# A change to a kernel

A Trainium2 kernel in raw Bass. Each change is traced through the code before it is run; then its result is given, and at the end why.

## The inputs

From the reference program:

~~~python
kernel_name = 'mk_vit_tower_d1_tok_img1024_r4_cdf952'
~~~

The reference program's inputs, by name, type and shape:

~~~text
x: float32 [16, 3, 256, 256]
L0_tok_scharr: float32 [2, 1, 3, 3]
L0_attn_W_dq: float32 [256, 64]
L0_attn_W_uq: float32 [64, 256]
L0_attn_W_dkv: float32 [256, 64]
L0_attn_W_uk: float32 [64, 256]
L0_attn_W_uv: float32 [64, 256]
L0_attn_W_o: float32 [256, 256]
L0_ffn_weight: float32 [256, 256]
~~~

## The kernel

This version passes the check below. Parts that the changes do not touch are left out, as marked.

~~~python
import concourse.bass as bass
from concourse import mybir
from contextlib import ExitStack
F32 = mybir.dt.float32
BF16 = mybir.dt.bfloat16
ALU = mybir.AluOpType
ACT = mybir.ActivationFunctionType
AX = mybir.AxisListType
P = 128
IMAGES = 16
CH = 3
S = 256
D = 256
T = S // P
DC = 64
H = 16
DK = D // H
GRAY = (0.2989, 0.587, 0.114)
EPS = 1e-5
TAPS = 3
FILTERS = 2
RB = 32
NB = S // RB
# ... lines 24 to 27 left out
W2 = D + 2
PARTS = 3
SLOTS = 2 * PARTS
SLOTS_OF_PART = (slice(0, 5, 4), slice(1, 6, 4), slice(2, 4))
PRODUCTS = 6
FROM_Q = ((0, 0), (1, 0), (0, 2))
FROM_K = ((4, 1), (4, 1), (3, 1))
OPERAND_LOADS = len(FROM_Q) + len(FROM_K)
KQ = PRODUCTS * DK
KM = KQ + PARTS
G = 4
NG = H // G
HALF = H // T
VW = 32
NQ = S // VW
MASK = -3.0e38
SCALE = DK ** -0.5
FIRST = -4
LAST = IMAGES + 2
H_RING = 5
# ... lines 48 to 53 stand in the diff
    return min(max(n + 1, 0), IMAGES)
def head_of(g, i):
    return (g // 2) * HALF + g % 2 + 2 * i
def need(engine, semaphore, count):
    if count > 0:
        engine.wait_ge(semaphore, count)
def build(nc, x, scharr, w_dq, w_uq, w_dkv, w_uk, w_uv, w_o, w_ffn, out):
    gray_dram = nc.dram_tensor("gray_padded", [IMAGES, S + 2, W2], F32, kind="Internal").ap()
    parts_dram = nc.dram_tensor("qk_parts", [IMAGES, SLOTS, T, P, S], BF16, kind="Internal").ap()
    with ExitStack() as ctx:
        def sb(name, shape, dt=F32):
            return ctx.enter_context(nc.sbuf_tensor(name, shape, dt))
        def sem(name):
            return ctx.enter_context(nc.semaphore(name))
        ident = sb("ident", [P, P])
        ident_bf = sb("ident_bf", [P, P], BF16)
        mask_qk = sb("mask_qk", [P, G, P], BF16)
        mask_kq = sb("mask_kq", [P, 2, P], BF16)
        ones = sb("ones", [PARTS * HALF, 2 * S], BF16)
        cap_kq = sb("cap_kq", [P, P])
        band = sb("band", [P, FILTERS, RB])
        w_c = sb("w_c", [P, T, 2 * DC])
        w_qk = sb("w_qk", [P, T, DK, HALF])
        w_v = sb("w_v", [P, D])
        w_out = sb("w_out", [P, T, D])
        w_sign = sb("w_sign", [P, T, D])
        power = sb("power", [P, T])
# ... lines 81 to 84 left out
        first = sb("first", [P, 1])
        raw_qk = sb("raw_qk", [P, D])
        raw_w = sb("raw_w", [P, T, D])
        above = sb("above", [P, T, D])
        signs = sb("signs", [P, T, D])
        x_sb = sb("x_sb", [P, 2, CH, T, D])
        gray = sb("gray", [P, 2, T, W2])
        rows = sb("rows", [P, 2, NB, D])
        edge = sb("edge", [P, T, FILTERS, D])
        h_ring = sb("h_ring", [P, H_RING, T, D])
        stats = sb("stats", [P, T, 6])
        mv = sb("mv", [P, T, 2])
        var = sb("var", [P, T])
        less = sb("less", [P, T])
        rstd = sb("rstd", [P, T])
        shift = sb("shift", [P, T])
# ... lines 101 to 103 left out
        parts = sb("parts", [P, 2, SLOTS, T, S], BF16)
        rest = sb("rest", [P, 2, T, S])
        q_st = sb("q_st", [P, ST_RING, T, HALF, S], BF16)
        k_st = sb("k_st", [P, ST_RING, T, HALF, S], BF16)
# ... lines 108 to 127 left out
        bank = ctx.enter_context(nc.psum_tensor("bank", [P, 8, 512], F32))
# ... lines 129 to 139 left out
        ps_z = bank[:, 7, :].rearrange("p (t d) -> p t d", t=T)
        ps_y = bank[:, 7, :].rearrange("p (t d) -> p t d", t=T)
        ps_qk = [bank[:, 7 - i, :].rearrange("p (t s) -> p t s", t=T) for i in range(2)]
        ps_w = bank[:, 7, :].rearrange("p (c o) -> p c o", c=T)
# ... lines 144 to 146 left out
        ones_in = sem("ones_in")
        ffn_in = sem("ffn_in")
        up_in = sem("up_in")
        weights_in = sem("weights_in")
# ... lines 151 to 160 left out
        signed = sem("signed")
        turned = sem("turned")
        up_ready = sem("up_ready")
        sign_ready = sem("sign_ready")
# ... lines 165 to 168 left out
        parts_out = [sem(f"parts_out{i}") for i in range(2)]
        third_out = [sem(f"third_out{i}") for i in range(2)]
        st_in = [[sem(f"st_in{s}{h}") for h in range(T)] for s in range(ST_RING)]
        row_in = [sem(f"row_in{h}") for h in range(2)]
# ... lines 173 to 182 stand in the diff
        less_done = sem("less_done")
        rstd_done = sem("rstd_done")
        shift_done = sem("shift_done")
        xn_done = sem("xn_done")
# ... lines 187 to 189 left out
        c_copied = sem("c_copied")
        qk_done = sem("qk_done")
        v_done = sem("v_done")
# ... lines 193 to 200 stand in the diff
        max_lo_done = sem("max_lo_done")
        cut = [sem(f"cut{i}") for i in range(4)]
        mt_done = sem("mt_done")
# ... lines 204 to 214 left out
        proj_done = sem("proj_done")
# ... lines 216 to 229 left out
        def _(sp):
            def load_x(n):
                need(sp, gray_done, upto(n - 2))
                sp.dma_start(x_sb[:, n % 2, :, :, :],
                             x[n:n + 1].rearrange("a c (t p) w -> p (a c) t w", p=P)
                             ).then_inc(x_in[n % 2], 16)
            def store_gray(n):
                need(sp, gray_done, n + 1)
                if n < 2:
                    sp.wait_ge(bordered, 1)
                sp.dma_start(gray_dram[n:n + 1, 1:S + 1, :].rearrange("a (t p) w -> p (a t) w", p=P),
                             gray[:, n % 2, :, :]).then_inc(gray_out[n % 2], 16)
            def load_rows(n):
                image = n * ((S + 2) * W2)
                need(sp, filters_done, T * upto(n - 2))
                need(sp, gray_out[n % 2], 16 * (n // 2 + 1))
                if n < 2:
                    sp.wait_ge(edges_out, 32)
                for dx in range(TAPS):
                    sp.dma_start(rows[dx * RB:(dx + 1) * RB, n % 2, :, :],
                                 bass.AP(gray_dram.tensor, image + dx, [[W2, RB], [RB * W2, NB], [1, D]])
                                 ).then_inc(rows_in[n % 2], 16)
                for r in range(RI - RB):
                    sp.dma_start(rows[FOOT + r * TAPS:FOOT + (r + 1) * TAPS, n % 2, :, :],
                                 bass.AP(gray_dram.tensor, image + (RB + r) * W2,
                                         [[1, TAPS], [RB * W2, NB], [1, D]])
                                 ).then_inc(rows_in[n % 2], 16)
            def store_slots(n, slots, done):
                sp.dma_start(parts_dram[n:n + 1, slots].rearrange("a c t p s -> p (a c t) s"),
                             parts[:, n % 2, slots, :, :].rearrange("p c t s -> p (c t) s")).then_inc(done, 16)
            def store_parts(n):
                sp.wait_ge(part1_done, n + 1)
                for slots in (slice(0, 2), slice(4, 6)):
                    store_slots(n, slots, parts_out[n % 2])
# ... lines 264 to 276 stand in the diff
                                     ).then_inc(st_in[n % ST_RING][hf], 16)
            def store_z(n):
                need(sp, z_done, n + 1)
                sp.dma_start(out[n:n + 1].rearrange("a (t p) d -> p (a t) d", p=P),
                             z[:, n % 2, :, :]).then_inc(z_out[n % 2], 16)
            def load_taps():
                sp.dma_start(taps_row[:, :, :, :].rearrange("p f y x -> p (f y x)"),
                             bass.AP(scharr.tensor, scharr.offset, [[0, FOOT], [1, FILTERS * TAPS * TAPS]])
                             ).then_inc(taps_in, 16)
                for r in range(RI - RB):
                    sp.dma_start(taps[FOOT + r * TAPS:FOOT + (r + 1) * TAPS, :, :].unsqueeze(3),
# ... lines 288 to 300 stand in the diff
            def set_ones():
                sp.wait_ge(ones_drawn, 1)
                for s in range(ST_RING):
                    sp.dma_start(k_st[KQ:KM, s, :, :, :].rearrange("p t h s -> p (t h s)"),
                                 ones[:, :]).then_inc(ones_in, 16)
            load_x(0)
            load_taps()
            sp.wait_ge(zeroed, 1)
# ... lines 309 to 339 stand in the diff
        def _(pool):
            def draw_diagonals():
# ... lines 342 to 355 left out
            def draw_masks():
                pool.wait_ge(cleared, 7)
                for m in (ident, ident_bf):
                    pool.affine_select(out=m[:, :], in_=m[:, :], compare_op=ALU.not_equal, fill=1.0, base=0,
                                       pattern=[[-1, P]], channel_multiplier=1).then_inc(drawn, 1)
                pool.affine_select(out=mask_qk[:, :, :], in_=mask_qk[:, :, :], compare_op=ALU.is_ge, fill=MASK,
# ... lines 362 to 366 left out
            def sum_edges(n):
                pool.wait_ge(abs_done, T * (n + 1))
                need(pool, y_done, upto(n - H_RING))
# ... lines 370 to 375 stand in the diff
                pool.tensor_scalar(var[:, :], mv[:, :, 1], EPS, None, ALU.add).then_inc(var_done, 1)
                pool.tensor_scalar(less[:, :], mv[:, :, 0], -1.0, None, ALU.mult).then_inc(less_done, 1)
# ... lines 378 to 384 stand in the diff
                need(pool, yn_done, T * n)
                pool.tensor_scalar(var2[:, :], mv2[:, :, 1], EPS, None, ALU.add).then_inc(var2_done, 1)
                pool.tensor_scalar(less2[:, :], mv2[:, :, 0], -1.0, None, ALU.mult).then_inc(less2_done, 1)
                pool.wait_ge(var2_done, n + 1)
                pool.tensor_tensor(rstd2[:, :], var2[:, :], power[:, :], ALU.pow).then_inc(rstd2_done, 1)
                pool.wait_ge(rstd2_done, n + 1)
                pool.wait_ge(less2_done, n + 1)
                pool.tensor_tensor(shift2[:, :], less2[:, :], rstd2[:, :], ALU.mult).then_inc(shift2_done, 1)
            def third_part(n):
                pool.wait_ge(part1_done, n + 1)
                pool.tensor_tensor(parts[:, n % 2, SLOTS_OF_PART[2], :, :], rest[:, :, :, :],
                                   parts[:, n % 2, SLOTS_OF_PART[1], :, :],
                                   ALU.subtract).then_inc(part2_done, 1)
            def cut_max(n, hf):
                k = 2 * n + hf + 1
                half = top[:, :, hf, :, :].rearrange("p t i x -> p t (i x)")
                pool.wait_ge(max_hi_done, NG * n + 2 * hf + 2)
                pool.wait_ge(max_lo_done, NG * n + 2 * hf + 2)
# ... lines 403 to 405 left out
                pool.tensor_tensor(top_rest[:, :, :], half, top_parts[:, :, 0, :],
                                   ALU.subtract).then_inc(cut[1], 1)
                pool.wait_ge(cut[1], k)
                pool.tensor_copy(top_parts[:, :, 1, :], top_rest[:, :, :]).then_inc(cut[2], 1)
# ... lines 410 to 415 stand in the diff
                need(pool, at_done, k - T)
                pool.tensor_tensor(attn[:, c, :, :, :].rearrange("p q x d -> p x q d"), u[:, c, :, :, 0:DK],
                                   recip[:, c, :, :].unsqueeze(3).to_broadcast([P, 2, NQ, DK]),
                                   ALU.mult).then_inc(attn_done, 1)
            pool.memset(zeros[:, :], 0.0).then_inc(zeroed, 1)
            pool.wait_ge(zeroed, 1)
            pool.memset(gray[:, :, :, 0:1], 0.0)
            pool.memset(gray[:, :, :, W2 - 1:W2], 0.0).then_inc(bordered, 1)
            pool.memset(power[:, :], -0.5).then_inc(cleared, 1)
# ... lines 425 to 429 left out
            pool.memset(ident_bf[:, :], 0.0).then_inc(cleared, 1)
            pool.memset(mask_qk[:, :, :], 0.0).then_inc(cleared, 1)
            pool.memset(mask_kq[:, :, :], 0.0).then_inc(cleared, 1)
            pool.memset(cap_kq[:, :], -MASK).then_inc(cleared, 1)
            draw_masks()
            pool.memset(ones[:, :], 1.0).then_inc(ones_drawn, 1)
# ... lines 436 to 442 stand in the diff
                    sum_edges(i + 2)
                    scale_x(i + 2)
                if live(i - 2):
# ... lines 446 to 464 stand in the diff
                    act.wait_ge(filters_done, T * n + t + 1)
                    nc.scalar.activation(edge[:, t, :, :], ps_edge[:, t, :, :], ACT.Abs).then_inc(abs_done, 1)
            def normalize_x(n):
                act.wait_ge(shift_done, n + 1)
                need(act, xt_done, n)
                for t in range(T):
                    nc.scalar.activation(xn[:, t, :], h_ring[:, n % H_RING, t, :], ACT.Identity,
                                         bias=shift[:, t:t + 1], scale=rstd[:, t:t + 1]).then_inc(xn_done, 1)
            def copy_xt(n):
                act.wait_ge(xt_done, n + 1)
                need(act, c_done, n)
                nc.scalar.copy(xn_t[:, :, :], ps_xt).then_inc(xt_copied, 1)
            def copy_c(n):
                act.wait_ge(c_done, n + 1)
                need(act, v_done, n)
                nc.scalar.copy(c_t[:, :], ps_c).then_inc(c_copied, 1)
            def first_part(n):
                need(act, parts_out[n % 2], 2 * 16 * (n // 2))
                need(act, third_out[n % 2], 16 * (n // 2))
# ... lines 484 to 489 stand in the diff
            def copy_v(n):
                act.wait_ge(v_done, n + 1)
                act.wait_ge(ones_set, 1)
                need(act, o_done, NG * upto(n - V_RING))
                nc.scalar.copy(v_ring[:, n % V_RING, :, :, 0:DK],
                               ps_v.rearrange("p t (h d) -> p t h d", d=DK)).then_inc(v_copied, 1)
            def copy_max_rows(n, hf):
                act.wait_ge(mt_done, 2 * n + hf + 1)
                need(act, row_in[0], 16 * (n + hf))
                need(act, row_in[1], 16 * n)
                nc.scalar.copy(top_rows[:, :], ps_mt[0:PARTS * HALF, 0:S]).then_inc(mt_copied, 1)
                act.wait_ge(mt_copied, 2 * n + hf + 1)
                act.dma_start(q_st[KQ:KM, n % ST_RING, hf, :, :], top_rows[:, :]).then_inc(row_in[hf], 16)
            def exp_first(n, g):
# ... lines 504 to 506 left out
                nc.scalar.activation(probs[:, g, :, 0:S], ps_k0, ACT.Exp, scale=SCALE).then_inc(exp0_done, 1)
            def exp_second(n, g):
                at = NG * n + g
                act.wait_ge(capped, at + 1)
                nc.scalar.activation(probs[:, g, :, S:S + P], ps_k1, ACT.Exp, scale=SCALE).then_inc(exp1_done, 1)
            def normalize_y(n):
                act.wait_ge(shift2_done, n + 1)
                need(act, yt_done, n)
                for t in range(T):
                    nc.scalar.activation(yn[:, t, :], y[:, n % 2, t, :], ACT.Identity,
                                         bias=shift2[:, t:t + 1], scale=rstd2[:, t:t + 1]).then_inc(yn_done, 1)
            def copy_yt(n):
                act.wait_ge(yt_done, n + 1)
                need(act, ffn_done, n)
                nc.scalar.copy(yn_t[:, :, :], ps_yt).then_inc(yt_copied, 1)
# ... lines 522 to 535 stand in the diff
                if live(i - 1):
                    copy_max_rows(i - 1, 1)
                if live(i + 1):
# ... lines 539 to 549 stand in the diff
                    exp_first(i - 1, 2)
                    exp_second(i - 1, 2)
                if live(i + 2):
# ... lines 553 to 560 stand in the diff
                if live(i + 2):
                    first_part(i + 2)
                if live(i + 3):
                    both_edges(i + 3)
# ... lines 565 to 567 left out
        def _(dve):
            def make_band():
                dve.wait_ge(taps_in, (1 + RI - RB) * 16)
                for dx in range(TAPS):
                    shift_rows = slice(dx * RB, (dx + 1) * RB)
                    nc.vector.tensor_copy(taps[shift_rows, :, :],
                                          taps_row[shift_rows, :, :, dx]).then_inc(taps_ready, 1)
                dve.wait_ge(taps_ready, TAPS)
                dve.wait_ge(drawn, 2 * TAPS)
                done = 0
                for f in range(FILTERS):
                    nc.vector.tensor_scalar(band[0:KC, f, :], diag[0:KC, 0, :], taps[0:KC, f, 0:1], None,
                                            ALU.mult).then_inc(band_step, 1)
                    done += 1
                    for dy in range(1, TAPS):
                        dve.wait_ge(band_step, done)
                        nc.vector.scalar_tensor_tensor(band[0:KC, f, :], diag[0:KC, dy, :], taps[0:KC, f, dy:dy + 1],
                                                       band[0:KC, f, :], ALU.mult, ALU.add).then_inc(band_step, 1)
                        done += 1
                dve.wait_ge(band_step, done)
                nc.vector.tensor_scalar(band[0:KC, :, :], band[0:KC, :, :], 0.5, None,
                                        ALU.mult).then_inc(band_ready, 1)
            def make_up():
                dve.wait_ge(up_in, 2 * 16)
                nc.vector.tensor_copy(w_qk[:, :, :, :],
                                      raw_qk[:, :].rearrange("p (t h d) -> p t d h", t=T, d=DK)
                                      ).then_inc(up_ready, 1)
            def make_signs():
                dve.wait_ge(ffn_in, 16)
                nc.vector.tensor_scalar(above[:, :, :], raw_w[:, :, :], 0.0, None, ALU.is_gt).then_inc(compared, 1)
                dve.wait_ge(compared, 1)
                nc.vector.scalar_tensor_tensor(signs[:, :, :], raw_w[:, :, :], 0.0, above[:, :, :],
                                               ALU.is_lt, ALU.subtract).then_inc(signed, 1)
            def copy_signs():
                dve.wait_ge(turned, 1)
                nc.vector.tensor_scalar(w_sign[:, :, :], ps_w, -1.0, None, ALU.mult).then_inc(sign_ready, 1)
            def rest_of_gray(n):
                g = gray[:, n % 2, :, 1:D + 1]
                dve.wait_ge(red_done, n + 1)
                nc.vector.scalar_tensor_tensor(g, x_sb[:, n % 2, 1, :, :], GRAY[1], g,
                                               ALU.mult, ALU.add).then_inc(green_done, 1)
                dve.wait_ge(green_done, n + 1)
                nc.vector.scalar_tensor_tensor(g, x_sb[:, n % 2, 2, :, :], GRAY[2], g,
                                               ALU.mult, ALU.add).then_inc(gray_done, 1)
            def measure_h(n):
                dve.wait_ge(h_done, n + 1)
                for t in range(T):
                    nc.vector.bn_stats(stats[:, t, :], h_ring[:, n % H_RING, t, :]).then_inc(stats_done, 1)
                need(dve, shift_done, n)
# ... lines 617 to 633 stand in the diff
                dve.wait_ge(hi_done, NG * n + g + 1)
                nc.vector.tensor_reduce(top[:, 1, g // 2, :, g % 2], ps_hi, AX.X, ALU.max,
                                        negate=True).then_inc(max_hi_done, 1)
# ... lines 637 to 649 left out
            def invert(n, c):
                dve.wait_ge(o_turned, NG * n + 2 * c + 2)
                nc.vector.reciprocal(recip[:, c, :, :], u[:, c, :, :, DK]).then_inc(recip_done, 1)
# ... lines 653 to 657 left out
            def add_y(n):
                dve.wait_ge(proj_done, n + 1)
                need(dve, yn_done, T * (n - 1))
                nc.vector.tensor_tensor(y[:, n % 2, :, :], ps_y, h_ring[:, n % H_RING, :, :],
                                        ALU.add).then_inc(y_done, 1)
            def measure_y(n):
                dve.wait_ge(y_done, n + 1)
                for t in range(T):
                    nc.vector.bn_stats(stats2[:, t, :], y[:, n % 2, t, :]).then_inc(stats2_done, 1)
                need(dve, shift2_done, n)
                for t in range(T):
                    dve.wait_ge(stats2_done, T * n + t + 1)
                    nc.vector.bn_aggr(mv2[:, t, :], stats2[:, t, :]).then_inc(mv2_done, 1)
            def add_z(n):
                dve.wait_ge(ffn_done, n + 1)
# ... lines 673 to 687 stand in the diff
                    turn_values(i - 2, 3)
                if live(i + 2):
                    measure_h(i + 2)
                if live(i):
                    max_hi(i, 0)
                if live(i - 2):
# ... lines 694 to 703 stand in the diff
                    turn_values(i - 1, 0)
                if live(i):
                    max_hi(i, 1)
# ... lines 707 to 716 stand in the diff
                    cap(i - 1, 2)
                if live(i - 1):
# ... lines 719 to 724 stand in the diff
                    max_lo(i, 2)
                if live(i - 2):
                    add_y(i - 2)
                if live(i - 1):
# ... lines 729 to 738 stand in the diff
                    max_lo(i, 3)
        @block.tensor
        def _(pe):
            two = G // 2
            def turn(dst, src, done):
                for c in range(T):
                    for t in range(T):
                        last = nc.tensor.transpose(dst[:, c, t * P:(t + 1) * P],
                                                   src[:, t, c * P:(c + 1) * P], ident[:, :])
                last.then_inc(done, 1)
# ... lines 749 to 754 left out
            def filters(n):
                pe.wait_ge(rows_in[n % 2], ROW_LOADS * 16 * (n // 2 + 1))
                need(pe, max_hi_done, NG * upto(n - 3))
                need(pe, abs_done, T * n)
# ... lines 759 to 765 left out
            def turn_x(n):
                pe.wait_ge(xn_done, T * (n + 1))
                need(pe, o_turned, NG * upto(n - 4) + (1 if live(n - 3) else 0))
                need(pe, rest_done, 2 * n)
# ... lines 770 to 788 left out
            def expand_v(n):
                pe.wait_ge(c_copied, n + 1)
                pe.wait_ge(rest_done, 2 * (n + 1))
# ... lines 792 to 795 left out
            def hi_scores(n, g):
                q = q_st[0:KQ, n % ST_RING, g // 2, :, :]
                k = k_st[0:KQ, n % ST_RING, g // 2, :, :]
                if g % 2 == 0:
                    pe.wait_ge(st_in[n % ST_RING][g // 2], OPERAND_LOADS * 16 * (n // ST_RING + 1))
# ... lines 801 to 850 left out
            def values(n, g):
                at = NG * n + g
                if g == 0:
                    pe.wait_ge(v_copied, n + 1)
# ... lines 855 to 864 left out
                for i in range(G):
                    nc.tensor.matmul(ps_o[i * VW:(i + 1) * VW, :], v_ring[:, n % V_RING, 0, head_of(g, i), :],
                                     probs[:, g, i, 0:S], start=True, stop=False, skip_group_check=True)
                for i in range(G):
                    last = nc.tensor.matmul(ps_o[i * VW:(i + 1) * VW, P:S],
                                            v_ring[:, n % V_RING, 1, head_of(g, i), :],
                                            probs[:, g, i, S:S + P], start=False, stop=True,
                                            skip_group_check=True)
                last.then_inc(o_done, 1)
            def turn_max(n, hf):
                pe.wait_ge(cut[3], 2 * n + hf + 1)
                if hf:
# ... lines 877 to 879 left out
                need(pe, mt_copied, 2 * n + hf)
                for t in range(T):
                    last = nc.tensor.transpose(ps_mt[0:PARTS * HALF, t * P:(t + 1) * P],
                                               top_parts[:, t, :, :].rearrange("p c h -> p (c h)"),
                                               ident_bf[:, :])
                last.then_inc(mt_done, 1)
            def project(n):
                pe.wait_ge(at_done, T * (n + 1))
                need(pe, z_done, upto(n - 1))
                need(pe, v_copied, upto(n + 3))
                product(ps_y, a_t[:, n % 2, :, :], w_out, proj_done)
            def turn_y(n):
                pe.wait_ge(yn_done, T * (n + 1))
                need(pe, o_turned, NG * upto(n + 1))
                need(pe, rest_done, 2 * upto(n + 4))
                turn(ps_yt, yn, yt_done)
            def feed_forward(n):
# ... lines 897 to 912 stand in the diff
                if live(i - 3):
                    turn_y(i - 3)
                if live(i - 1):
# ... lines 916 to 921 stand in the diff
                    values(i - 1, 0)
                if live(i):
                    hi_scores(i, 1)
# ... lines 925 to 934 stand in the diff
                    key_scores_first(i - 1, 2)
                    key_scores_second(i - 1, 2)
                    values(i - 1, 1)
                if live(i):
                    hi_scores(i, 2)
# ... lines 940 to 945 stand in the diff
                    pe.wait_ge(up_ready, 1)
                if live(i):
                    turn_max(i, 0)
                if i == 2:
                    pe.wait_ge(out_in, 16)
                if live(i - 2):
                    project(i - 2)
                if live(i - 1):
                    key_scores_first(i - 1, 3)
                    key_scores_second(i - 1, 3)
                    values(i - 1, 2)
# ... lines 957 to 968 stand in the diff
    import numpy as _np
    import concourse.bacc as _bacc
# ... lines 971 to 978 left out
    out = nc.dram_tensor("out_dram", (IMAGES, S, D), F32, kind="ExternalOutput").ap()
# ... lines 980 to 982 left out
~~~

## The check

Each version is built for the chip and then run in the instruction-level simulator with its race detector on. The run must end, and the outputs must be finite and agree with the reference within bounds. A version can fail by a data race, a semaphore race, a deadlock, NaN or inf, wrong values, a read of memory that it has not written, or a refusal by the build. The simulator fills memory that was never written with NaN and refuses most reads of bytes that still belong to an earlier tile. The race detector takes semaphore waits and drains, with what follows from them, as order. Queue order serves between TensorE's matmuls and transposes, except in the row-tile case below; on another engine it does not order a compute instruction's write after an earlier compute instruction's read, whatever the distance. It also counts as data races, when nothing orders them, two engines on one PSUM bank and 32-partition quadrant, reads included; two matmuls from different row tiles of one tiling mode into one bank and quadrant; and two Pool instructions in which different Q7 cores both read or both write the same 16 partitions, the cores being counted from each operand's start partition. A wait on an engine's compute instruction covers its earlier compute instructions. Most reads of SBUF or PSUM bytes last written under another tensor's name are refused, padding included.

## Change 1, to the kernel above

~~~diff
--- before.py
+++ after.py
@@ -48,6 +48,7 @@
 V_RING = 4
 ST_RING = 3
 ON_VECTOR = 2
+BY_SCALAR = 4
 def live(n):
     return 0 <= n < IMAGES
 def upto(n):
@@ -173,10 +174,12 @@
         z_out = [sem(f"z_out{s}") for s in range(2)]
         red_done = sem("red_done")
         green_done = sem("green_done")
+        scaled = sem("scaled")
         gray_done = sem("gray_done")
         filters_done = sem("filters_done")
         abs_done = sem("abs_done")
         h_done = sem("h_done")
+        top_h_done = sem("top_h_done")
         stats_done = sem("stats_done")
         mv_done = sem("mv_done")
         var_done = sem("var_done")
@@ -193,8 +196,10 @@
         v_copied = sem("v_copied")
         part0_done = sem("part0_done")
         rest_done = sem("rest_done")
+        key_part1_done = sem("key_part1_done")
         part1_done = sem("part1_done")
         part2_done = sem("part2_done")
+        key_part2_done = sem("key_part2_done")
         hi_done = sem("hi_done")
         lo_done = sem("lo_done")
         max_hi_done = sem("max_hi_done")
@@ -264,13 +269,15 @@
             def store_third(n):
                 sp.wait_ge(part2_done, n + 1)
                 store_slots(n, SLOTS_OF_PART[2], third_out[n % 2])
-            def load_operands(n, hf):
+            def load_operands(n, hf, tensors=(0, 1)):
                 slot = T * P * S
                 sp.wait_ge(parts_out[n % 2], 2 * 16 * (n // 2 + 1))
-                sp.wait_ge(third_out[n % 2], 16 * (n // 2 + 1))
                 need(sp, k1_done, NG * (n - ST_RING + 1))
                 for j in range(len(FROM_Q)):
-                    for st, (first, stride) in ((q_st, FROM_Q[j]), (k_st, FROM_K[j])):
+                    if j == 2:
+                        sp.wait_ge(third_out[n % 2], 16 * (n // 2 + 1))
+                    for i in tensors:
+                        st, (first, stride) = ((q_st, FROM_Q[j]), (k_st, FROM_K[j]))[i]
                         sp.dma_start(st[j * 2 * DK:(j + 1) * 2 * DK, n % ST_RING, hf, :, :],
                                      bass.AP(parts_dram.tensor, (n * SLOTS + first) * slot + hf * P * S,
                                              [[HALF * S, DK], [stride * slot, 2], [1, HALF * S]])
@@ -288,13 +295,6 @@
                                  bass.AP(scharr.tensor, scharr.offset,
                                          [[1, TAPS], [TAPS * TAPS, FILTERS], [TAPS, TAPS], [1, 1]]),
                                  allow_slow_non_contiguous=True).then_inc(taps_in, 16)
-            def load_projections():
-                sp.dma_start(w_c[:, :, 0:DC], w_dq.rearrange("(t p) c -> p t c", p=P)).then_inc(weights_in, 16)
-                sp.dma_start(w_c[:, :, DC:2 * DC], w_dkv.rearrange("(t p) c -> p t c", p=P)
-                             ).then_inc(weights_in, 16)
-                sp.dma_start(raw_qk[0:DC, :], w_uq).then_inc(up_in, 16)
-                sp.dma_start(raw_qk[DC:2 * DC, :], w_uk).then_inc(up_in, 16)
-                sp.dma_start(w_v[DC:2 * DC, :], w_uv).then_inc(weights_in, 16)
             def load_outputs():
                 sp.dma_start(raw_w[:, :, :], w_ffn.rearrange("(t p) i -> p t i", p=P)).then_inc(ffn_in, 16)
                 sp.dma_start(w_out[:, :, :], w_o.rearrange("(t p) n -> p t n", p=P)).then_inc(out_in, 16)
@@ -309,31 +309,46 @@
             for row in (0, S + 1):
                 sp.dma_start(gray_dram[:, row, :], zeros[:, :]).then_inc(edges_out, 16)
             load_x(1)
-            for i in range(FIRST, LAST + 1):
-                if i == -4:
-                    store_gray(0)
-                    load_rows(0)
-                    load_projections()
-                    store_gray(1)
-                    load_x(2)
-                    load_rows(1)
-                    set_ones()
+            store_gray(0)
+            load_rows(0)
+            store_gray(1)
+            load_x(2)
+            load_rows(1)
+            load_x(3)
+            store_gray(2)
+            load_rows(2)
+            store_parts(0)
+            store_third(0)
+            load_operands(0, 0, (0,))
+            load_operands(0, 1)
+            store_gray(3)
+            load_rows(3)
+            set_ones()
+            load_x(4)
+            store_parts(1)
+            store_third(1)
+            load_operands(1, 0)
+            load_operands(1, 1)
+            load_x(5)
+            load_outputs()
+            for i in range(1, LAST + 1):
+                if i == 1:
+                    store_gray(4)
+                    load_rows(4)
                 if live(i + 1):
                     store_parts(i + 1)
                     store_third(i + 1)
-                if live(i + 5) and i >= -2:
+                if live(i + 5):
                     load_x(i + 5)
                 if live(i + 1):
                     load_operands(i + 1, 0)
                     load_operands(i + 1, 1)
-                if live(i + 4) and i >= -2:
+                if live(i + 4):
                     store_gray(i + 4)
                 if live(i - 3):
                     store_z(i - 3)
-                if live(i + 4) and i >= -2:
+                if live(i + 4):
                     load_rows(i + 4)
-                if i == -1:
-                    load_outputs()
             for s in range(2):
                 sp.wait_ge(z_out[s], 16 * IMAGES // 2)
         @block.gpsimd
@@ -370,6 +385,9 @@
                 need(pool, xn_done, T * upto(n - H_RING))
                 pool.tensor_tensor(h_ring[:, n % H_RING, :, :], edge[:, :, 0, :], edge[:, :, 1, :],
                                    ALU.add).then_inc(h_done, 1)
+            def root_x(n):
+                pool.wait_ge(var_done, n + 1)
+                pool.tensor_tensor(rstd[:, :], var[:, :], power[:, :], ALU.pow).then_inc(rstd_done, 1)
             def scale_x(n):
                 pool.wait_ge(mv_done, T * (n + 1))
                 need(pool, xn_done, T * n)
@@ -378,7 +396,7 @@
                 pool.wait_ge(var_done, n + 1)
                 pool.tensor_tensor(rstd[:, :], var[:, :], power[:, :], ALU.pow).then_inc(rstd_done, 1)
                 pool.wait_ge(rstd_done, n + 1)
-                pool.wait_ge(less_done, n + 1)
+                pool.wait_ge(less_done, n + 1 - ON_VECTOR)
                 pool.tensor_tensor(shift[:, :], less[:, :], rstd[:, :], ALU.mult).then_inc(shift_done, 1)
             def scale_y(n):
                 pool.wait_ge(mv2_done, T * (n + 1))
@@ -410,6 +428,15 @@
                 pool.wait_ge(cut[2], k)
                 pool.tensor_tensor(top_parts[:, :, 2, :], top_rest[:, :, :], top_parts[:, :, 1, :],
                                    ALU.subtract).then_inc(cut[3], 1)
+            def rest_of_gray(n):
+                g = gray[:, n % 2, :, 1:D + 1]
+                k = (CH - 1) * (n - BY_SCALAR)
+                pool.wait_ge(red_done, n + 1)
+                pool.wait_ge(scaled, k + 1)
+                pool.tensor_tensor(g, x_sb[:, n % 2, 1, :, :], g, ALU.add).then_inc(green_done, 1)
+                pool.wait_ge(scaled, k + 2)
+                pool.wait_ge(green_done, n + 1)
+                pool.tensor_tensor(g, x_sb[:, n % 2, 2, :, :], g, ALU.add).then_inc(gray_done, 1)
             def normalize(n, c):
                 k = T * n + c + 1
                 pool.wait_ge(recip_done, k)
@@ -436,7 +463,9 @@
             pool.memset(v_ring[:, :, :, :, DK:VW], 1.0).then_inc(ones_set, 1)
             pool.wait_ge(drawn, 2 * TAPS + 5)
             pool.wait_ge(ones_set, 1)
-            for i in range(FIRST, LAST + 1):
+            for n in range(ON_VECTOR):
+                root_x(n)
+            for i in range(LAST + 1):
                 if live(i - 1):
                     cut_max(i - 1, 1)
                 if live(i + 2):
@@ -446,19 +475,45 @@
                     normalize(i - 2, 1)
                 if live(i + 1) and i + 1 >= ON_VECTOR:
                     third_part(i + 1)
+                if i == 1:
+                    rest_of_gray(4)
                 if live(i):
                     cut_max(i, 0)
+                if live(i + 4) and i > 0:
+                    rest_of_gray(i + 4)
                 if live(i - 1):
                     normalize(i - 1, 0)
                 if live(i - 2):
                     scale_y(i - 2)
         @block.scalar
         def _(act):
+            def load_projections():
+                act.dma_start(w_c[:, :, 0:DC], w_dq.rearrange("(t p) c -> p t c", p=P)).then_inc(weights_in, 16)
+                act.dma_start(w_c[:, :, DC:2 * DC], w_dkv.rearrange("(t p) c -> p t c", p=P)
+                             ).then_inc(weights_in, 16)
+                act.dma_start(raw_qk[0:DC, :], w_uq).then_inc(up_in, 16)
+                act.dma_start(raw_qk[DC:2 * DC, :], w_uk).then_inc(up_in, 16)
+                act.dma_start(w_v[DC:2 * DC, :], w_uv).then_inc(weights_in, 16)
+            def load_first_keys():
+                act.wait_ge(parts_out[0], 2 * 16)
+                for j in range(len(FROM_K)):
+                    if j == 2:
+                        act.wait_ge(third_out[0], 16)
+                    first, stride = FROM_K[j]
+                    act.dma_start(k_st[j * 2 * DK:(j + 1) * 2 * DK, 0, 0, :, :],
+                                  bass.AP(parts_dram.tensor, first * T * P * S,
+                                          [[HALF * S, DK], [stride * T * P * S, 2], [1, HALF * S]])
+                                  ).then_inc(st_in[0][0], 16)
             def first_gray(n):
                 act.wait_ge(x_in[n % 2], 16 * (n // 2 + 1))
                 need(act, gray_out[n % 2], 16 * (n // 2))
                 nc.scalar.activation(gray[:, n % 2, :, 1:D + 1], x_sb[:, n % 2, 0, :, :],
                                      ACT.Copy, scale=GRAY[0]).then_inc(red_done, 1)
+            def scale_colors(n):
+                first_gray(n)
+                for c in range(1, CH):
+                    nc.scalar.activation(x_sb[:, n % 2, c, :, :], x_sb[:, n % 2, c, :, :],
+                                         ACT.Copy, scale=GRAY[c]).then_inc(scaled, 1)
             def both_edges(n):
                 need(act, h_done, n)
                 for t in range(T):
@@ -484,6 +539,11 @@
                 act.wait_ge(qk_done, n + 1)
                 for i in (1, 0):
                     nc.scalar.copy(parts[:, n % 2, 4 * i, :, :], ps_qk[i]).then_inc(part0_done, 1)
+            def second_part_halves(n):
+                for k, i in enumerate((1, 0)):
+                    act.wait_ge(rest_done, 2 * n + k + 1)
+                    nc.scalar.copy(parts[:, n % 2, 1 + 4 * i, :, :], rest[:, i, :, :]
+                                   ).then_inc(part1_done if k else key_part1_done, 1)
             def second_part(n):
                 act.wait_ge(rest_done, 2 * (n + 1))
                 nc.scalar.copy(parts[:, n % 2, SLOTS_OF_PART[1], :, :], rest[:, :, :, :]).then_inc(part1_done, 1)
@@ -522,14 +582,31 @@
             act.wait_ge(warmed, 1)
             nc.scalar.activation(first[:, :], first[:, :], ACT.Copy)
             act.wait_ge(bordered, 1)
-            for i in range(FIRST, LAST + 1):
-                if i == FIRST:
-                    first_gray(0)
-                    first_gray(1)
+            first_gray(0)
+            first_gray(1)
+            load_projections()
+            both_edges(0)
+            normalize_x(0)
+            first_gray(2)
+            copy_xt(0)
+            copy_c(0)
+            first_part(0)
+            second_part_halves(0)
+            both_edges(1)
+            copy_v(0)
+            first_gray(3)
+            normalize_x(1)
+            load_first_keys()
+            copy_xt(1)
+            copy_c(1)
+            first_part(1)
+            second_part_halves(1)
+            both_edges(2)
+            for i in range(LAST + 1):
                 if live(i - 1):
                     exp_first(i - 1, 0)
                     exp_second(i - 1, 0)
-                if live(i + 1):
+                if live(i + 1) and i + 1 >= ON_VECTOR:
                     second_part(i + 1)
                 if live(i - 3):
                     copy_yt(i - 3)
@@ -539,11 +616,13 @@
                     copy_v(i + 1)
                 if live(i + 2):
                     normalize_x(i + 2)
+                if i == 1:
+                    scale_colors(4)
                 if live(i - 1):
                     exp_first(i - 1, 1)
                     exp_second(i - 1, 1)
-                if live(i + 4) and i >= 0:
-                    first_gray(i + 4)
+                if live(i + 4) and i > 0:
+                    scale_colors(i + 4)
                 if live(i + 2):
                     copy_xt(i + 2)
                 if live(i - 1):
@@ -553,8 +632,6 @@
                     copy_c(i + 2)
                 if live(i):
                     copy_max_rows(i, 0)
-                if i in (-2, -1):
-                    first_gray(i + 4)
                 if live(i - 1):
                     exp_first(i - 1, 3)
                     exp_second(i - 1, 3)
@@ -617,17 +694,34 @@
                 for t in range(T):
                     dve.wait_ge(stats_done, T * n + t + 1)
                     nc.vector.bn_aggr(mv[:, t, :], stats[:, t, :]).then_inc(mv_done, 1)
+            def sum_and_scale(n):
+                for t in range(T):
+                    dve.wait_ge(abs_done, T * n + t + 1)
+                    nc.vector.tensor_tensor(h_ring[:, n % H_RING, t, :], edge[:, t, 0, :], edge[:, t, 1, :],
+                                            ALU.add).then_inc(h_done if t else top_h_done, 1)
+                    dve.wait_ge(h_done if t else top_h_done, n + 1)
+                    nc.vector.bn_stats(stats[:, t, :], h_ring[:, n % H_RING, t, :]).then_inc(stats_done, 1)
+                need(dve, xn_done, T * n)
+                for t in range(T):
+                    dve.wait_ge(stats_done, T * n + t + 1)
+                    nc.vector.bn_aggr(mv[:, t, :], stats[:, t, :]).then_inc(mv_done, 1)
+                dve.wait_ge(mv_done, T * (n + 1))
+                nc.vector.tensor_scalar(var[:, :], mv[:, :, 1], EPS, None, ALU.add).then_inc(var_done, 1)
+                dve.wait_ge(rstd_done, n + 1)
+                nc.vector.scalar_tensor_tensor(shift[:, :], mv[:, :, 0], -1.0, rstd[:, :],
+                                               ALU.mult, ALU.mult).then_inc(shift_done, 1)
+            def third_part_halves(n):
+                for k, i in enumerate((1, 0)):
+                    dve.wait_ge(part1_done if k else key_part1_done, n + 1)
+                    nc.vector.tensor_tensor(parts[:, n % 2, 2 + i, :, :], rest[:, i, :, :],
+                                            parts[:, n % 2, 1 + 4 * i, :, :], ALU.subtract
+                                            ).then_inc(part2_done if k else key_part2_done, 1)
             def rest_of_parts(n):
                 need(dve, part2_done, n)
                 for k, i in enumerate((1, 0)):
                     dve.wait_ge(part0_done, 2 * n + k + 1)
                     nc.vector.tensor_tensor(rest[:, i, :, :], ps_qk[i], parts[:, n % 2, 4 * i, :, :],
                                             ALU.subtract).then_inc(rest_done, 1)
-            def third_part(n):
-                dve.wait_ge(part1_done, n + 1)
-                nc.vector.tensor_tensor(parts[:, n % 2, SLOTS_OF_PART[2], :, :], rest[:, :, :, :],
-                                        parts[:, n % 2, SLOTS_OF_PART[1], :, :],
-                                        ALU.subtract).then_inc(part2_done, 1)
             def max_hi(n, g):
                 if g % 2 == 0:
                     need(dve, cut[1], 2 * n - 1 + g // 2)
@@ -673,15 +767,21 @@
                 need(dve, z_out[n % 2], 16 * (n // 2))
                 nc.vector.tensor_tensor(z[:, n % 2, :, :], ps_z, y[:, n % 2, :, :], ALU.add).then_inc(z_done, 1)
             nc.vector.memset(first[:, :], 0.0).then_inc(warmed, 1)
-            for i in range(FIRST, LAST + 1):
-                if i == FIRST:
-                    rest_of_gray(0)
-                    rest_of_gray(1)
-                    make_band()
-                if live(i + 1):
+            rest_of_gray(0)
+            rest_of_gray(1)
+            make_band()
+            make_up()
+            sum_and_scale(0)
+            rest_of_gray(2)
+            rest_of_parts(0)
+            third_part_halves(0)
+            sum_and_scale(1)
+            rest_of_gray(3)
+            rest_of_parts(1)
+            third_part_halves(1)
+            for i in range(LAST + 1):
+                if live(i + 1) and i + 1 >= ON_VECTOR:
                     rest_of_parts(i + 1)
-                    if i + 1 < ON_VECTOR:
-                        third_part(i + 1)
                 if live(i - 1):
                     cap(i - 1, 0)
                 if live(i - 2):
@@ -694,10 +794,6 @@
                     invert(i - 2, 1)
                 if live(i):
                     max_lo(i, 0)
-                if i == -3:
-                    make_up()
-                if i == 1:
-                    make_signs()
                 if live(i - 1):
                     cap(i - 1, 1)
                 if live(i - 1):
@@ -707,10 +803,8 @@
                     max_lo(i, 1)
                 if live(i - 2):
                     turn_attn(i - 2, 1)
-                if i == 1:
-                    copy_signs()
-                if live(i + 4) and i >= -2:
-                    rest_of_gray(i + 4)
+                if i == 2:
+                    make_signs()
                 if live(i - 3):
                     add_z(i - 3)
                 if live(i - 1):
@@ -719,6 +813,8 @@
                     turn_values(i - 1, 1)
                 if live(i):
                     max_hi(i, 2)
+                if i == 2:
+                    copy_signs()
                 if live(i - 1):
                     invert(i - 1, 0)
                 if live(i):
@@ -729,10 +825,10 @@
                     cap(i - 1, 3)
                 if live(i - 1):
                     turn_values(i - 1, 2)
+                if live(i):
+                    max_hi(i, 3)
                 if live(i - 2):
                     measure_y(i - 2)
-                if live(i):
-                    max_hi(i, 3)
                 if live(i - 1):
                     turn_attn(i - 1, 0)
                 if live(i):
@@ -897,16 +993,20 @@
                 pe.wait_ge(yt_copied, n + 1)
                 need(pe, v_copied, upto(n + 4))
                 product(ps_z, yn_t, w_sign, ffn_done)
+            def keep_warm(count):
+                for _ in range(count):
+                    nc.tensor.matmul(bank[:, 5, :], ident_bf[:, :], mask_qk[:, :, :], start=True, stop=True)
             pe.wait_ge(drawn, 2 * TAPS + 5)
+            keep_warm(36)
             pe.wait_ge(band_ready, 1)
             for i in range(FIRST, LAST + 1):
+                if i == 1:
+                    pe.wait_ge(ones_in, ST_RING * 16)
                 if live(i - 1):
                     key_scores_first(i - 1, 0)
                     key_scores_second(i - 1, 0)
                 if live(i - 2):
                     values(i - 2, 3)
-                if i == 0:
-                    pe.wait_ge(ones_in, ST_RING * 16)
                 if live(i):
                     hi_scores(i, 0)
                     lo_scores(i, 0)
@@ -916,6 +1016,8 @@
                     turn_max(i - 1, 1)
                 if live(i + 1):
                     expand_v(i + 1)
+                if i == -1:
+                    keep_warm(10)
                 if live(i - 1):
                     key_scores_first(i - 1, 1)
                     key_scores_second(i - 1, 1)
@@ -925,10 +1027,6 @@
                     lo_scores(i, 1)
                 if live(i + 2):
                     turn_x(i + 2)
-                if i == 1:
-                    pe.wait_ge(signed, 1)
-                    pe.wait_ge(v_copied, 3)
-                    turn(ps_w, signs, turned)
                 if live(i - 3):
                     feed_forward(i - 3)
                 if live(i - 1):
@@ -940,6 +1038,10 @@
                     lo_scores(i, 2)
                 if i == -2:
                     pe.wait_ge(weights_in, 3 * 16)
+                if i == 2:
+                    pe.wait_ge(signed, 1)
+                    pe.wait_ge(v_copied, 4)
+                    turn(ps_w, signs, turned)
                 if live(i + 2):
                     compress(i + 2)
                 if i == -2:
@@ -957,12 +1059,14 @@
                 if live(i):
                     hi_scores(i, 3)
                     lo_scores(i, 3)
-                if i == 1:
+                if i == 2:
                     pe.wait_ge(sign_ready, 1)
                 if live(i + 2):
                     expand_qk(i + 2)
                 if live(i + 3):
                     filters(i + 3)
+                if i == -3:
+                    keep_warm(10)
 _INS = ['x', 'L0_tok_scharr', 'L0_attn_W_dq', 'L0_attn_W_uq', 'L0_attn_W_dkv', 'L0_attn_W_uk',
         'L0_attn_W_uv', 'L0_attn_W_o', 'L0_ffn_weight']
 def kernel(**inputs):
~~~

### Trace

1. The diff, hunk by hunk.
- `BY_SCALAR = 4`. New semaphores: `scaled`, `top_h_done`, `key_part1_done`, `key_part2_done`.
- `load_operands` takes `tensors`, and waits for `third_out` only before j = 2.
- `load_projections` moves from SP to ACT. SP gets a straight-line prologue, and its loop starts at 1.
- Pool: `root_x`, a `less_done` offset of `ON_VECTOR`, and `rest_of_gray` for images 4 up. Its loop starts at 0.
- ACT: `load_first_keys`, `scale_colors` in place in `x_sb`, `second_part_halves`, and a prologue.
- DVE: `sum_and_scale`, `third_part_halves`, a prologue. `make_signs` and `copy_signs` move from i = 1 to i = 2, and `max_hi(i, 3)` goes before `measure_y`.
- PE: `keep_warm` into bank 5, the `ones_in` wait at i = 1, and the sign transposes into `ps_w` (bank 7) at i = 2.

2. Operand loads. For j = 0 and 1, Q reads slot 0 and K reads slots 4 and 5. `store_parts` writes slots 0:2 and 4:6, and both stores are in `parts_out`. Slots 2 and 3 are read only at j = 2, after `third_out`. For image 0, half 0, SP adds 3 × 16 and ACT's `load_first_keys` adds 3 × 16 to `st_in[0][0]`, which makes the 96 that `OPERAND_LOADS * 16` asks for. Could image 2's stores meet ACT's waits? They need `part1_done` 3, which ACT raises after `load_first_keys`. They cannot.

3. Ones rows. `hi_scores` reads `k_st[0:KQ]`, so rows 96 to 98 are not in it. `key_scores_first(0, 0)` comes at i = 1, after the moved `ones_in` wait. The body of `lo_scores` is left out.

4. Gray. Does Pool's increment of `gray_done` for image 4 follow DVE's for image 3? `scale_colors(4)` waits for `x_in[0]` at 48. `load_x(4)` is issued after `store_gray(3)`, which waits for `gray_done` 4, so it does. Pool waits for `scaled` 1 and 2 and for `green_done` 5. `load_x(6)` needs `gray_done` 5 before it refills slot 0, so the in-place scaling has no reader left. All of `rest_of_gray`'s Pool operands start at partition 0, so each Q7 core keeps its own partitions there.

5. Statistics. In `sum_and_scale(1)`, the `stats` write follows the earlier wait for `mv_done` 2. The `mv` write follows `xn_done` 2, and `var` follows `rstd_done` 1. `root_x(1)` writes `rstd` after `var_done` 2, which DVE raises after `xn_done` 2. `scale_x(2)` waits for `xn_done` 4, and its `less_done` threshold is 2 + 1 − 2 = 1, the first increment. For images 0 and 1 only the second half raises `h_done`. `both_edges(2)` waits for 2 of them, and the earlier top-half read is covered.

6. Parts. Key half: slot 3 = `rest[:, 1]` − slot 5, after `key_part1_done`. Query half: slot 2 = `rest[:, 0]` − slot 1, after `part1_done`. `rest_of_parts(1)` waits for `part2_done` 1, which covers both readers of `rest`. The order of ACT's copies matches `rest_done` 1, 2 and then 3, 4.

7. Prologue deadlock. SP's `store_gray(2)` needs DVE's third gray, which needs ACT's `first_gray(2)` after `normalize_x(0)`. That needs `shift_done` 1, from `filters(0)` and Pool's `root_x(0)`. SP's `store_parts(0)` needs `part1_done`, ahead of ACT's `load_first_keys`. PE then goes through `turn_x(0)`, `compress(0)`, `expand_qk(0)`, `filters(1)`, `expand_v(0)`, and each has its ACT copy in that order. At i = 1, SP's `store_gray(4)` needs Pool's `rest_of_gray(4)`, whose predecessors need only the prologue and images 0 to 2. No cycle appears.

8. `keep_warm`: `ident_bf` and `mask_qk` are drawn before the `drawn` wait of 11, and the output is 512 fp32, one bank. Who else owns bank 5? That map is left out. All three calls precede any score matmul, but a bank of `ps_edge` there would be in use. The printed lines do not settle it.

9. Signs at i = 2. `ps_w` and `ps_y` are both `bank[:, 7, :]`. PE's order at i = 2 is: wait for `signed`, `v_copied` 4, `turn(ps_w, signs, turned)`, `compress(4)`, `turn_max(2, 0)`, `out_in`, `project(0)`, key scores and values, `hi_scores(2, 3)`, `lo_scores(2, 3)`, and only then `pe.wait_ge(sign_ready, 1)`. At i = 1, where this stood before, `live(i - 2)` was false and no `project` lay between. Now `project(0)` does.

10. What holds `project(0)`? `at_done` 2, `z_done` `upto(-1)` = 0, and `v_copied` 4. `v_copied` comes from ACT. DVE calls `turn_attn(0, 1)` at i = 2 before `make_signs`, and `copy_signs` stands later, after `max_hi(2, 2)`. The attention of image 0 can thus be ready before `ps_w` is read, and `z_done` asks for nothing.

11. Does `turn_max(2, 0)` close it? `cut[3]` at 5 rests on `max_hi_done` 10 and `max_lo_done` 10, i.e. `max_hi(2, 1)` and `max_lo(2, 1)`, both ahead of `copy_signs`. `mt_copied` 4 belongs to image 1. Three of its lines are left out, and so are waits in `compress` and the score functions. A wait there for `max_lo(2, 2)` would cover `copy_signs`, while one for `max_hi(2, 2)` would not. No printed line supplies it.

12. Consequence: `project(0)` on PE can write bank 7, quadrants 0 to 3, while DVE's `tensor_scalar(w_sign, ps_w, ...)` reads it or has yet to read it. The Trainium skill's PSUM page says that a TensorE write and a VectorE read on one bank and quadrant at once are a collision. An overwritten `ps_w` would spoil `w_sign` for every image too.

13. Forecast. The prologue, the split parts and the gray hand-over close by their waits. The open fault is bank 7 between the sign transposes and `project(0)`, where `sign_ready` is waited for too late. It is reported as a data race before any output is compared. The doubt lies in the left-out waits of `turn_max` and in the bank map.

Verdict before the run: it fails with a data race (chance of passing: 42 in 100).

### Result

The version failed with a data race.

~~~text
PsumBankConflict: PSUM bank conflict (core 0): DVE READ(bank) and the earlier PE WRITE(bank) both use PSUM bank 7, partitions 0-31, and nothing orders them: the earlier instruction is PE instruction #447 and engine DVE is only synchronized with PE instructions through #439.
Prior Instruction I-4471 :  PE Matmult out=[dt.float32@bank_set+3840:[[4096, 128], [1, 256]]] in=[dt.float32@w_out_set+256:[[512, 128], [1, 256]], dt.float32@a_t_set+384:[[1024, 128], [1, 128]]] start_tensor_calc=False stop_tensor_calc=True tile_size=(128, 128) tile_position=(0, 0)  update:S[proj_done]++1
Current Instruction I-2846 : DVE TensorScalarPtr wait:S[turned]>=1 out=[dt.float32@w_sign_set:[[512, 128], [1, 512]]] in=[dt.float32@bank_set+3584:[[4096, 128], [1, 512]], -1] op0=AluOpType.mult reverse0=False op1=AluOpType.bypass reverse1=False apply_transpose=False is_tensor_scalar_addr=False is_scalar_tensor_tensor=False is_tensor_tensor_scan=False negate_second_output=False  update:S[sign_ready]++1
~~~

## Trying a fix

Steps 9, 10 and 12 found this fault: PE instruction #447, a matmul of `project(0)`, writes bank 7 unordered with the read by `copy_signs`, since DVE is synchronized with PE only through #439. The `sign_ready` wait must precede `project(0)`, not `expand_qk(4)`.

~~~diff
--- before.py
+++ after.py
@@ -1051,4 +1051,5 @@
                 if i == 2:
                     pe.wait_ge(out_in, 16)
+                    pe.wait_ge(sign_ready, 1)
                 if live(i - 2):
                     project(i - 2)
@@ -1060,6 +1061,4 @@
                     hi_scores(i, 3)
                     lo_scores(i, 3)
-                if i == 2:
-                    pe.wait_ge(sign_ready, 1)
                 if live(i + 2):
                     expand_qk(i + 2)
~~~

`project(0)` now starts after `copy_signs` has read `ps_w`, and `expand_qk(4)` stays behind the same wait. The new risk is a deadlock, but `copy_signs` follows `max_hi(2, 2)` and `turn_values(1, 1)`, whose PE producers are issued before `project(0)`, as is the transpose that raises `turned`. No cycle shows. A second fault in the steady-state gray hand-over or behind a left-out wait remains possible. Chance of passing: 88 in 100.

The patched version passed the check.

The run confirms that the moved wait closes the conflict without a deadlock; the patched version was not run on a chip. The patch cures the fault and keeps the sign block at i = 2. It gives up some overlap: `project(0)`, and the key scores, the values and `hi_scores(2, 3)` issued after it, can no longer run ahead of `copy_signs`. The same wait directly before `compress(4)` would also cover the read, but would hold PE earlier.

## Why change 1 failed

The deciding rule, in the check and on the Trainium skill's PSUM page, is that two engines may not meet unordered in one bank and quadrant. Before the change the sign block ran at i = 1, where `live(i - 2)` is false, and `sign_ready` was met before `project(0)` at i = 2. That page says a collision raises an error and that colliding reads return wrong data. By the code, an overwrite before the read would also corrupt `w_sign`, so a chip is exposed too (not run).

The trace in hindsight. Steps 9 to 12 decided the case and hold: same bank, late `sign_ready` wait, and no printed wait of `project(0)` covering `copy_signs`.

Step 2 is false where it says that Q reads slot 0 for j = 0 and 1: `FROM_Q[1]` is `(1, 0)`, so j = 1 reads slot 1. `store_parts` writes `slice(0, 2)`, so `parts_out` still covers it.

Step 7 is false where it says the predecessors of Pool's `rest_of_gray(4)` "need only the prologue and images 0 to 2". At i = 1 Pool first runs `sum_edges(3)` and `scale_x(3)`, and `sum_edges(3)` waits for `abs_done` 8, image 3's filters. `load_rows(3)` is in SP's prologue, so the conclusion that no cycle appears still holds, and the patched version ran to its end.

Step 11 rested on left-out lines of `turn_max`, `compress` and the scores; the message settles that they give no order. Step 8's doubt about bank 5 is settled for the simulator by the pass of the patched version, which keeps `keep_warm`.

To carry over. When a one-time PSUM use moves to a later loop trip, list which calls become live between its write and the wait for its reader, and check whether any of them uses the same bank and quadrant with no wait that orders it against the write or the read.
